# A change to a kernel

A Trainium2 kernel in Tile for eight cores. Each change is traced through the code before it is run; then its result is given, and at the end why.

## The reference

~~~python
import numpy as np
import jax
import jax.numpy as jnp
def _softmax(x, axis=-1):
    return jax.nn.softmax(x, axis=axis)
def _gelu(x):
    return jax.nn.gelu(x, approximate=True)
def _silu(x):
    return jax.nn.silu(x)
def _sigmoid(x):
    return jax.nn.sigmoid(x)
def _layernorm(x, axis=-1, eps=1e-05):
    m = jnp.mean(x, axis=axis, keepdims=True)
    v = jnp.var(x, axis=axis, keepdims=True)
    return (x - m) / jnp.sqrt(v + eps)
def _scatter_add(tgt, idx, src, axis=0):
    return tgt.at[idx].add(src)
def _segment_sum(src, seg, n):
    return jax.ops.segment_sum(src, seg, n)
kernel_name = 'mk_macaron_d1_jaxref_r8_b32a26'
def setup_float32(seed: int=0):
    np.random.seed(seed)
    _w = jnp.asarray
    def _L0_attn_setup():
        import jax, jax.numpy as jnp
        import numpy as np
        D_MODEL = 256
        N_HEADS = 16
        HEAD_DIM = D_MODEL // N_HEADS
        ROPE_THETA = 10000.0
        BATCH = 2
        SEQ_LEN = 256
        def _apply_rope(x):
            S = x.shape[2]
            inv_freq = 1.0 / ROPE_THETA ** (jnp.arange(0, HEAD_DIM, 2, dtype=jnp.float32) / HEAD_DIM)
            t = jnp.arange(S, dtype=jnp.float32)
            freqs = jnp.outer(t, inv_freq)
            cos = jnp.cos(freqs)
            sin = jnp.sin(freqs)
            x1 = x[..., 0::2]
            x2 = x[..., 1::2]
            rot = jnp.stack([x1 * cos - x2 * sin, x1 * sin + x2 * cos], axis=-1)
            return rot.reshape(x.shape)
        key = jax.random.key(0)
        ks = jax.random.split(key, 5)
        scale = 1.0 / np.sqrt(D_MODEL)
        x = jax.random.normal(ks[0], (BATCH, SEQ_LEN, D_MODEL), dtype=jnp.float32)
        Wq = jax.random.normal(ks[1], (D_MODEL, D_MODEL), dtype=jnp.float32) * scale
        Wk = jax.random.normal(ks[2], (D_MODEL, D_MODEL), dtype=jnp.float32) * scale
        Wv = jax.random.normal(ks[3], (D_MODEL, D_MODEL), dtype=jnp.float32) * scale
        Wo = jax.random.normal(ks[4], (D_MODEL, D_MODEL), dtype=jnp.float32) * scale
        return {'x': x, 'Wq': Wq, 'Wk': Wk, 'Wv': Wv, 'Wo': Wo}
    _L0_attn_in = _L0_attn_setup()
    def _L0_ffn_setup():
        import jax, jax.numpy as jnp
        import numpy as np
        EPS = 1e-08
        def _bit_quant(w):
            scale = jnp.maximum(jnp.mean(jnp.abs(w)), EPS)
            w_ternary = jnp.clip(jnp.round(w / scale), -1.0, 1.0)
            return w + jax.lax.stop_gradient(w_ternary - w)
        key = jax.random.key(0)
        k = jax.random.split(key, 5)
        emb, dff = (256, 1024)
        B, S = (4, 256)
        x = jax.random.normal(k[0], (B, S, emb), dtype=jnp.float32)
        w1 = jax.random.normal(k[1], (dff, emb), dtype=jnp.float32) * 0.02
        b1 = jax.random.normal(k[2], (dff,), dtype=jnp.float32) * 0.02
        w2 = jax.random.normal(k[3], (emb, dff), dtype=jnp.float32) * 0.02
        b2 = jax.random.normal(k[4], (emb,), dtype=jnp.float32) * 0.02
        return {'x': x, 'w1': w1, 'b1': b1, 'w2': w2, 'b2': b2}
    _L0_ffn_in = _L0_ffn_setup()
    _d = {'L0_attn_x': _L0_attn_in['x'], 'L0_attn_Wq': _L0_attn_in['Wq'], 'L0_attn_Wk': _L0_attn_in['Wk'], 'L0_attn_Wv': _L0_attn_in['Wv'], 'L0_attn_Wo': _L0_attn_in['Wo'], 'L0_ffn_w1': _L0_ffn_in['w1'], 'L0_ffn_b1': _L0_ffn_in['b1'], 'L0_ffn_w2': _L0_ffn_in['w2'], 'L0_ffn_b2': _L0_ffn_in['b2']}
    _x0 = _d['L0_attn_x']
    _d['L0_attn_x'] = jax.random.normal(jax.random.fold_in(jax.random.key(0), 1), (16, 256, 256), dtype=_x0.dtype)
    del _x0
    return _d
def reference_float32(L0_attn_x, L0_attn_Wq, L0_attn_Wk, L0_attn_Wv, L0_attn_Wo, L0_ffn_w1, L0_ffn_b1, L0_ffn_w2, L0_ffn_b2):
    def _L0_attn_ref(x, Wq, Wk, Wv, Wo):
        import jax, jax.numpy as jnp
        import numpy as np
        D_MODEL = 256
        N_HEADS = 16
        HEAD_DIM = D_MODEL // N_HEADS
        ROPE_THETA = 10000.0
        BATCH = 2
        SEQ_LEN = 256
        def _apply_rope(x):
            S = x.shape[2]
            inv_freq = 1.0 / ROPE_THETA ** (jnp.arange(0, HEAD_DIM, 2, dtype=jnp.float32) / HEAD_DIM)
            t = jnp.arange(S, dtype=jnp.float32)
            freqs = jnp.outer(t, inv_freq)
            cos = jnp.cos(freqs)
            sin = jnp.sin(freqs)
            x1 = x[..., 0::2]
            x2 = x[..., 1::2]
            rot = jnp.stack([x1 * cos - x2 * sin, x1 * sin + x2 * cos], axis=-1)
            return rot.reshape(x.shape)
        B, S, _ = x.shape
        q = (x @ Wq.T).reshape(B, S, N_HEADS, HEAD_DIM).transpose(0, 2, 1, 3)
        k = (x @ Wk.T).reshape(B, S, N_HEADS, HEAD_DIM).transpose(0, 2, 1, 3)
        v = (x @ Wv.T).reshape(B, S, N_HEADS, HEAD_DIM).transpose(0, 2, 1, 3)
        q = _apply_rope(q)
        k = _apply_rope(k)
        scores = jnp.einsum('bhqd,bhkd->bhqk', q, k) / np.sqrt(HEAD_DIM).astype(np.float32)
        causal = jnp.tril(jnp.ones((S, S), dtype=bool))
        scores = jnp.where(causal, scores, -jnp.inf)
        attn = jax.nn.softmax(scores, axis=-1)
        out = jnp.einsum('bhqk,bhkd->bhqd', attn, v)
        out = out.transpose(0, 2, 1, 3).reshape(B, S, N_HEADS * HEAD_DIM)
        return out @ Wo.T
    def _L0_ffn_ref(x, w1, b1, w2, b2):
        import jax, jax.numpy as jnp
        import numpy as np
        EPS = 1e-08
        def _bit_quant(w):
            scale = jnp.maximum(jnp.mean(jnp.abs(w)), EPS)
            w_ternary = jnp.clip(jnp.round(w / scale), -1.0, 1.0)
            return w + jax.lax.stop_gradient(w_ternary - w)
        w1q = _bit_quant(w1)
        w2q = _bit_quant(w2)
        h = jnp.einsum('bsd,fd->bsf', x, w1q) + b1
        h = jax.nn.gelu(h, approximate=False)
        return jnp.einsum('bsf,df->bsd', h, w2q) + b2
    x = L0_attn_x
    x = x + 0.5 * _L0_ffn_ref(_layernorm(x, axis=-1), L0_ffn_w1, L0_ffn_b1, L0_ffn_w2, L0_ffn_b2)
    x = x + _L0_attn_ref(_layernorm(x, axis=-1), L0_attn_Wq, L0_attn_Wk, L0_attn_Wv, L0_attn_Wo)
    x = x + 0.5 * _L0_ffn_ref(_layernorm(x, axis=-1), L0_ffn_w1, L0_ffn_b1, L0_ffn_w2, L0_ffn_b2)
    return x
_drawn_inputs = setup_float32
def setup_float32(seed=0):
    import zlib
    import numpy as np
    out = dict(_drawn_inputs(seed))
    spreads = {}
    factors = {'L0_attn_Wq': 8.0,
     'L0_attn_Wk': 8.0,
     'L0_attn_Wv': 8.0,
     'L0_attn_Wo': 8.0,
     'L0_ffn_b1': 8.0,
     'L0_ffn_b2': 200.0}
    for name, (base, spread) in spreads.items():
        noise = np.random.default_rng([zlib.crc32(name.encode()), seed]).standard_normal(out[name].shape)
        drawn = base * np.exp(spread * noise) if base else spread * noise
        out[name] = jnp.asarray(drawn.astype(out[name].dtype))
    for name, factor in factors.items():
        out[name] = (out[name] * factor).astype(out[name].dtype)
    return out
def setup_inputs():
    return {k: jnp.asarray(v).astype(jnp.bfloat16) for k, v in setup_float32(0).items()}
def reference(**inputs):
    out = reference_float32(**{k: v.astype(jnp.float32) for k, v in inputs.items()})
    return jax.tree.map(lambda v: v.astype(jnp.bfloat16), out)
~~~

## The kernel

This version passes the check below.

~~~python
import numpy as np
import concourse.bass as bass
from concourse import mybir
from concourse.replica_groups import (
    CoreAddress,
    get_dma_mask_from_physical,
    logical_to_physical_core_id,
)
BF = mybir.dt.bfloat16
F16 = mybir.dt.float16
F32 = mybir.dt.float32
I16 = mybir.dt.int16
ACT = mybir.ActivationFunctionType
ALU = mybir.AluOpType
AX = mybir.AxisListType
ET = mybir.EngineType
BIG = 60000.0
C_CS, C_PAD, C_T1, C_T2, C_E, C_END = 0, 32, 96, 128, 160, 672
def input_shard_spec():
    return {"L0_attn_x": (("core_a", "core_b", "hbm"), None, None)}
def _table():
    c = np.zeros((128, C_END), np.float16)
    p = np.arange(128)
    r = p % 32
    e = np.zeros((128, 4, 128))
    for s in range(4):
        e[p, s, 32 * s + r] = BIG
    c[:, C_E:C_END] = e.reshape(128, 512)
    k = np.arange(32)
    c[:, C_T1:C_T2] = np.where(k[None, :] > r[:, None], -BIG, 0.0)
    c[:, C_T2:C_E] = np.where(k[None, :] < r[:, None], -BIG, 0.0)
    inv = 1.0 / 10000.0 ** (np.arange(0, 16, 2, dtype=np.float32) / 16)
    fr = np.outer(np.arange(256, dtype=np.float32), inv).reshape(2, 128, 8).transpose(1, 0, 2)
    c[:, C_CS:C_PAD] = np.stack([np.cos(fr), np.sin(fr)], axis=2).reshape(128, 32)
    pad = np.zeros((128, 2, 2, 16))
    i = np.arange(15)
    for t in range(2):
        blk = (t * 128 + p) // 16
        pad[:, t, 0, 1:] = np.where(blk[:, None] == i[None, :], BIG, 0.0)
        pad[:, t, 1, 0] = 1.0
        pad[:, t, 1, 1:] = np.where(blk[:, None] > i[None, :], -BIG, 0.0)
    c[:, C_PAD:C_T1] = pad.reshape(128, 64)
    return c
def kernel(tc, ins, outs):
    nc = tc.nc
    V, S, G, T = nc.vector, nc.scalar, nc.gpsimd, nc.tensor
    out = outs[0]
    x_in = ins["L0_attn_x"]
    with (
        tc.sbuf_pool(name="cst", bufs=1) as cst,
        tc.sbuf_pool(name="wk", bufs=2) as wk,
        tc.psum_pool(name="ps", bufs=1) as ps,
        tc.manual_schedule(engines={ET.PE, ET.Activation, ET.DVE, ET.Pool, ET.SP}),
    ):
        w1T = cst.tile([128, 2, 1024], BF, name="w1T")
        xt = cst.tile([128, 2, 2, 256], BF, name="xt")
        nc.sync.dma_start(out=xt[:, 0], in_=x_in[0].rearrange("(t p) d -> p t d", p=128))
        nc.sync.dma_start(out=w1T[:], in_=ins["L0_ffn_w1"][:, :], transpose=True)
        w2T = cst.tile([128, 8, 256], BF, name="w2T")
        nc.sync.dma_start(out=w2T[:], in_=ins["L0_ffn_w2"][:, :], transpose=True)
        S.preload_act_table(ACT.Gelu)
        b1r = cst.tile([8, 128], BF, name="b1r")
        nc.scalar.dma_start(out=b1r[:], in_=ins["L0_ffn_b1"][:].rearrange("(c p) -> c p", p=128))
        b2b = cst.tile([128, 256], BF, name="b2b")
        nc.scalar.dma_start(out=b2b[:], in_=ins["L0_ffn_b2"][:].rearrange("(o d) -> o d", o=1).broadcast_to([128, 256]))
        nc.scalar.dma_start(out=xt[:, 1], in_=x_in[1].rearrange("(t p) d -> p t d", p=128))
        ctab = nc.inline_tensor(_table(), name="ctab")
        cf = cst.tile([128, C_E], F16, name="cf")
        nc.scalar.dma_start(out=cf[:], in_=ctab[:, 0:C_E])
        wqkT = cst.tile([128, 2, 2, 256], BF, name="wqkT")
        wvT = cst.tile([128, 2, 256], BF, name="wvT")
        woT = cst.tile([128, 2, 256], BF, name="woT")
        nc.sync.dma_start(out=wqkT[:, :, 0], in_=ins["L0_attn_Wq"][:, :], transpose=True)
        nc.sync.dma_start(out=wqkT[:, :, 1], in_=ins["L0_attn_Wk"][:, :], transpose=True)
        nc.sync.dma_start(out=wvT[:], in_=ins["L0_attn_Wv"][:, :], transpose=True)
        nc.sync.dma_start(out=woT[:], in_=ins["L0_attn_Wo"][:, :], transpose=True)
        cE = cst.tile([128, 4, 128], F16, name="cE")
        nc.sync.dma_start(out=cE[:].rearrange("p s m -> p (s m)"), in_=ctab[:, C_E:C_END])
        onesh = cst.tile([128, 128], F16, name="onesh")
        G.memset(onesh[:], 1.0)
        idt = cst.tile([128, 128], F16, name="idt")
        G.affine_select(out=idt[:], in_=onesh[:], pattern=[[1, 128]], compare_op=ALU.is_equal, fill=0.0, base=0, channel_multiplier=-1)
        idh = idt[:]
        halfh = cst.tile([128, 128], F16, name="halfh")
        G.memset(halfh[:], 0.5)
        idt5 = cst.tile([128, 128], F16, name="idt5")
        G.affine_select(out=idt5[:], in_=halfh[:], pattern=[[1, 128]], compare_op=ALU.is_equal, fill=0.0, base=0, channel_multiplier=-1)
        E = cE
        tri = [cf[:, C_T1:C_T2], cf[:, C_T2:C_E]]
        cs = cf[:, C_CS:C_PAD].rearrange("p (t k i) -> p t k i", t=2, k=2)
        pad = cf[:, C_PAD:C_T1].rearrange("p (t q o e) -> p t q o e", t=2, q=2, o=1)
        warm = cst.tile([128, 256], F16, name="warm")
        V.memset(warm[:], 0.0)
        def warmup(n, dst, start=True):
            for _ in range(n):
                T.matmul(dst, lhsT=warm[:, 0:128], rhs=warm[:, 0 : dst.shape[-1]], start=start, stop=True, skip_group_check=True)
        onef = cst.tile([128, 128], F32, name="onef")
        V.memset(onef[:], 1.0 / 262144.0)
        nop = cst.tile([1, 2], F16, name="nop")
        mhalf = cst.tile([128, 2], F32, name="mhalf")
        G.memset(mhalf[:], -0.5)
        qk = [[cst.tile([128, 2, 16, 32], F16, name=f"qk{b}{t}") for t in range(2)] for b in range(2)]
        vaug = [cst.tile([128, 2, 16, 17], F16, name=f"v{b}") for b in range(2)]
        def pads(b, t):
            G.memset(vaug[b][:, t, :, 16:17], 1.0)
            G.tensor_copy(qk[b][t][:, :, :, 16:32], pad[:, t].broadcast_to([128, 2, 16, 16]))
        def big(name):
            return ps.tile([128, 2, 512], F32, name=name, tag="p1", bufs=2)
        def one(shape, dt, name):
            return ps.tile(shape, dt, name=name, tag="p2", bufs=3)
        def scratch(shape, dt, name):
            return ps.tile(shape, dt, name=name, tag="m", bufs=1)
        mv, rs, st_ = {}, {}, {}
        def ln_a(key, srcs):
            st = wk.tile([128, 2, 6], F32, name="st", tag="st", bufs=2)
            for t in range(2):
                V.bn_stats(out=st[:, t], in_=srcs[t])
            st_[key] = st
        def ln_b(key):
            m = wk.tile([128, 2, 2], F32, name="mv", tag="mv", bufs=3)
            for t in range(2):
                V.bn_aggr(out=m[:, t], in_=st_[key][:, t])
            r = wk.tile([128, 2], F32, name="rs", tag="rs", bufs=3)
            V.tensor_scalar(out=r[:], in0=m[:, :, 1], scalar1=1e-5, scalar2=None, op0=ALU.add)
            G.tensor_tensor(out=r[:], in0=r[:], in1=mhalf[:], op=ALU.pow)
            mv[key], rs[key] = m, r
        xh_, nb_ = {}, {}
        def ln_x(key, t, src, eng=None):
            xh = wk.tile([128, 256], F16, name="xh", tag="xh", bufs=4)
            (eng or V).tensor_scalar(out=xh[:], in0=src, scalar1=mv[key][:, t, 0:1], scalar2=rs[key][:, t : t + 1], op0=ALU.subtract, op1=ALU.mult)
            xh_[key, t] = xh
        def ln_nb(key):
            nb = wk.tile([128, 2], F32, name="nb", tag="nb", bufs=2)
            G.tensor_tensor(out=nb[:], in0=mv[key][:, :, 0], in1=rs[key][:], op=ALU.mult)
            G.tensor_scalar(out=nb[:], in0=nb[:], scalar1=-1.0, scalar2=None, op0=ALU.mult)
            nb_[key] = nb
        def ln_xs(key, t, src):
            xh = wk.tile([128, 256], F16, name="xh", tag="xh", bufs=4)
            S.activation(xh[:], src, ACT.Identity, bias=nb_[key][:, t : t + 1], scale=rs[key][:, t : t + 1])
            xh_[key, t] = xh
        def ln_T(key, t, pT):
            for c in range(2):
                T.transpose(pT[:, c, t * 128 : (t + 1) * 128], xh_[key, t][:, c * 128 : (c + 1) * 128], idh)
        def new_pT():
            return scratch([128, 2, 256], F16, "pT")
        def evac(dst, src, eng):
            if eng == "act":
                S.copy(dst, src)
            else:
                V.tensor_copy(dst, src)
        def new_xT():
            return wk.tile([128, 2, 256], F16, name="xT", tag="xT", bufs=3)
        part, sc = {}, {}
        def absum(w, nm, dve, which):
            flat = w[:].rearrange("p a b -> p (a b)")
            if nm not in part:
                pt = cst.tile([128, 2 if dve else 1], F32, name="part" + nm)
                part[nm] = pt[:]
            pt = part[nm]
            if "d" in which:
                V.tensor_reduce(out=pt[:, 0:1], in_=flat[:, 0:dve], axis=AX.X, op=ALU.add, apply_absolute_value=True)
            if "a" in which:
                junk = wk.tile([128, 2048], BF, name="junk", tag="junk", bufs=1)
                S.activation(junk[:, dve:2048], flat[:, dve:2048], ACT.Abs, accum_out=pt[:, (1 if dve else 0) : (2 if dve else 1)])
        def scale_mm(nm, tot):
            k = part[nm].shape[-1]
            for i in range(k):
                T.matmul(tot, lhsT=onef[:], rhs=part[nm][:, i : i + 1], start=(i == 0), stop=(i == k - 1))
        def scale(nm, tot):
            s = cst.tile([128, 2], F32, name="sc" + nm)
            V.tensor_scalar(out=s[:, 0:1], in0=tot, scalar1=1e-8, scalar2=None, op0=ALU.max)
            V.reciprocal(s[:, 1:2], s[:, 0:1])
            sc[nm] = s
        tmps = {}
        def quant1(nm, i, view, shape):
            tmp = wk.tile(shape, I16, name="tmp", tag="tmp" + nm, bufs=2)
            V.tensor_scalar(out=tmp[:], in0=view, scalar1=sc[nm][:, 1:2], scalar2=1.0, op0=ALU.mult, op1=ALU.min)
            tmps[nm, i] = tmp
        def quant2(nm, i, view, wmul):
            V.tensor_scalar(out=view, in0=tmps[nm, i][:], scalar1=-1.0, scalar2=wmul, op0=ALU.max, op1=ALU.mult)
        def ffn1(i, xT, hT):
            o = one([128, 2, 256], F32, "hp")
            for k in range(2):
                f = 2 * i + k
                for c in range(2):
                    T.matmul(o[:, k], lhsT=w1T[:, c, f * 128 : (f + 1) * 128], rhs=xT[:, c], start=(k == 0 and c == 0), stop=True, skip_group_check=True)
            for k in range(2):
                f = 2 * i + k
                S.activation(hT[:, f], o[:, k], ACT.Gelu, bias=b1[:, f : f + 1])
        def ffn1t(t, i, xT, hT):
            o = one([128, 4, 128], F32, "hq")
            tok = slice(t * 128, (t + 1) * 128)
            for k in range(4):
                f = 4 * i + k
                for c in range(2):
                    T.matmul(o[:, k], lhsT=w1T[:, c, f * 128 : (f + 1) * 128], rhs=xT[:, c, tok], start=(k == 0 and c == 0), stop=True, skip_group_check=True)
            for k in range(4):
                f = 4 * i + k
                S.activation(hT[:, f, tok], o[:, k], ACT.Gelu, bias=b1[:, f : f + 1])
        def ffn2(t, i, rt, hT):
            for f in (2 * i, 2 * i + 1):
                T.matmul(rt, lhsT=hT[:, f, t * 128 : (t + 1) * 128], rhs=w2T[:, f], start=False, stop=True, skip_group_check=True)
        def new_hT():
            return wk.tile([128, 8, 256], F16, name="hT", tag="hT")
        def resid_init(b, rt, with_x):
            for t in range(2):
                T.matmul(rt[t], lhsT=idt5[:], rhs=b2b[:], start=True, stop=True, skip_group_check=True)
            if with_x:
                for t in range(2):
                    T.matmul(rt[t], lhsT=idh, rhs=xt[:, b, t], start=False, stop=True, skip_group_check=True)
        def new_resid(name):
            r = big(name)
            return r, [r[:, 0, 0:256], r[:, 1, 0:256]]
        x1 = [cst.tile([128, 2, 256], F32, name=f"x1_{b}") for b in range(2)]
        x2 = [cst.tile([128, 2, 256], F32, name=f"x2_{b}") for b in range(2)]
        qkT1 = cst.tile([128, 2, 4, 256], F16, name="qkT1")
        kT = [cst.tile([128, 4, 256], F16, name="kT0"), qkT1[:, 1]]
        qT = [cst.tile([128, 4, 256], F16, name="qT0"), qkT1[:, 0]]
        qT2 = [cst.tile([128, 4, 256], F16, name=f"qT2{b}") for b in range(2)]
        pTt = [cst.tile([128, 16, 384], F16, name=f"pT{b}") for b in range(2)]
        qs_, qp_, vp_ = {}, {}, {}
        def qkv_mm(b, t, xT):
            tok = slice(t * 128, (t + 1) * 128)
            qp = one([128, 2, 256], F32, "qp")
            for c in range(2):
                for two in range(2):
                    T.matmul(
                        qp[:, two],
                        lhsT=xT[:, c, tok],
                        rhs=wqkT[:, c].rearrange("p q (h i two) -> p two (q h) i", i=8, two=2)[:, two],
                        start=(c == 0 and two == 0),
                        stop=True,
                        skip_group_check=True,
                    )
            qs = wk.tile([128, 2, 32, 8], F16, name="qs", tag="qs")
            S.copy(qs[:].rearrange("p a h i -> p (a h i)"), qp[:].rearrange("p a n -> p (a n)"))
            qs_[b, t] = qs
        def v_mm(b, t, xT):
            vp = scratch([128, 256], F32, "vp")
            for c in range(2):
                T.matmul(vp[:], lhsT=xT[:, c, t * 128 : (t + 1) * 128], rhs=wvT[:, c], start=(c == 0), stop=(c == 1))
            S.copy(vaug[b][:, t, :, 0:16], vp[:].rearrange("p (h d) -> p h d", d=16))
        def rope(b, t, P, P2):
            t1 = wk.tile([128, 2, 32, 8], F16, name="t1", tag="t1")
            t2 = wk.tile([128, 2, 32, 8], F16, name="t2", tag="t2")
            flat = qs_[b, t][:].rearrange("p a h i -> p (a h) i")
            P.tensor_tensor(out=t1[:].rearrange("p a h i -> p (a h) i"), in0=flat, in1=cs[:, t, 0:1].broadcast_to([128, 64, 8]), op=ALU.mult)
            P.tensor_tensor(out=t2[:].rearrange("p a h i -> p (a h) i"), in0=flat, in1=cs[:, t, 1:2].broadcast_to([128, 64, 8]), op=ALU.mult)
            dst = qk[b][t][:].rearrange("p q h e -> p (q h) e")
            P2.tensor_tensor(out=dst[:, :, 0:8], in0=t1[:, 0], in1=t2[:, 1], op=ALU.subtract)
            P2.tensor_tensor(out=dst[:, :, 8:16], in0=t1[:, 1], in1=t2[:, 0], op=ALU.add)
        def rope2(b, t, P):
            t1 = wk.tile([128, 2, 32, 8], F16, name="t1", tag="t1")
            t2 = wk.tile([128, 2, 32, 8], F16, name="t2", tag="t2")
            flat = qs_[b, t][:].rearrange("p a h i -> p (a h) i")
            V.tensor_tensor(out=t1[:].rearrange("p a h i -> p (a h) i"), in0=flat, in1=cs[:, t, 0:1].broadcast_to([128, 64, 8]), op=ALU.mult)
            P.tensor_tensor(out=t2[:].rearrange("p a h i -> p (a h) i"), in0=flat, in1=cs[:, t, 1:2].broadcast_to([128, 64, 8]), op=ALU.mult)
            dst = qk[b][t][:].rearrange("p q h e -> p (q h) e")
            G.tensor_tensor(out=dst[:, :, 0:8], in0=t1[:, 0], in1=t2[:, 1], op=ALU.subtract)
            G.tensor_tensor(out=dst[:, :, 8:16], in0=t1[:, 1], in1=t2[:, 0], op=ALU.add)
        def rope01():
            rope(0, 1, V, V)
        def transpose_qk(b, t, between, pool=None):
            if pool is None:
                pq = [one([128, 4, 128], F16, "pqq"), one([128, 4, 128], F16, "pqk")]
            else:
                whole = pool([128, 8, 128], F16, "pq")
                pq = [whole[:, 0:4], whole[:, 4:8]]
            flat = qk[b][t][:].rearrange("p q h e -> p (q h e)")
            for q in range(2):
                for g in range(4):
                    T.transpose(pq[q][:, g], flat[:, (4 * q + g) * 128 : (4 * q + g + 1) * 128], idh)
            if between:
                between()
            V.tensor_copy(qT[b][:, :, t * 128 : (t + 1) * 128], pq[0][:, :])
            S.copy(kT[b][:, :, t * 128 : (t + 1) * 128], pq[1][:, :])
        def tri_mask(o, r, which):
            dia = o.rearrange("p (a n) -> p a n", n=128)[:, 0:3:2]
            m = tri[which][r].rearrange("p (a n) -> p a n", a=1).broadcast_to([32, 2, 32])
            for s in range(4):
                T.matmul(dia[:, :, 32 * s : 32 * s + 32], lhsT=E[r, s], rhs=m, start=(s == 0), stop=True, skip_group_check=True)
        def pass1(n, fill=0):
            b, hh = divmod(n, 8)
            g, hf = divmod(hh, 2)
            sp = big("sp")
            warmup(fill, sp[:, 1, 384:512])
            for jj in range(2):
                j = hf * 2 + jj
                tri_mask(sp[:, jj], slice(32 * j, 32 * j + 32), 0)
            for jj in range(2):
                j = hf * 2 + jj
                r = slice(32 * j, 32 * j + 32)
                T.matmul(sp[:, jj, 0:128], lhsT=qT[b][r, g, 0:128], rhs=kT[b][r, g, 0:128], start=False, stop=True, skip_group_check=True)
            for jj in range(2):
                j = hf * 2 + jj
                r = slice(32 * j, 32 * j + 32)
                T.matmul(sp[:, jj, 128:384], lhsT=qT[b][r, g, 128:256], rhs=kT[b][r, g, :], start=False, stop=True, skip_group_check=True)
            h0 = g * 4 + hf * 2
            V.tensor_reduce(out=qk[b][0][:, 0, h0 : h0 + 2, 16], in_=sp[:, :, 0:128], axis=AX.X, op=ALU.max, negate=True)
            V.tensor_reduce(out=qk[b][1][:, 0, h0 : h0 + 2, 16], in_=sp[:, :, 128:384], axis=AX.X, op=ALU.max, negate=True)
        def retrans(n):
            b, hh = divmod(n, 8)
            g = hh // 2
            pq = scratch([128, 256], F16, "pq2")
            for t in range(2):
                flat = qk[b][t][:, 0].rearrange("p h e -> p (h e)")
                T.transpose(pq[:, t * 128 : (t + 1) * 128], flat[:, g * 128 : (g + 1) * 128], idh)
            S.copy(qT2[b][:, g], pq[:])
        def pass2_head(b, h, sp):
            g, j = divmod(h, 4)
            r = slice(32 * j, 32 * j + 32)
            tri_mask(sp, r, 1)
            T.matmul(sp[:, 0:256], lhsT=kT[b][r, g, 0:128], rhs=qT2[b][r, g, :], start=False, stop=True, skip_group_check=True)
            T.matmul(sp[:, 256:384], lhsT=kT[b][r, g, 128:256], rhs=qT2[b][r, g, 128:256], start=False, stop=True, skip_group_check=True)
            S.activation(pTt[b][:, h, :], sp[:, 0:384], ACT.Exp)
        def heads2(n):
            b, hh = divmod(n, 8)
            g, odd = divmod(hh, 2)
            return b, ([4 * g + 2, 4 * g] if odd == 0 else [4 * g + 1, 4 * g + 3])
        def pass2(n, which=(0, 1), dummy=0):
            b, hs = heads2(n)
            for i in which:
                sp = one([128, 512], F32, "sp2")
                warmup(dummy, sp[:, 384:512])
                pass2_head(b, hs[i], sp[:])
        def pass2_big(n):
            b, hs = heads2(n)
            sp = big("sp2b")
            for i in range(2):
                pass2_head(b, hs[i], sp[:, i])
        o_s = {}
        def av_mm(b, t, op, heads):
            pT = pTt[b]
            for h in heads:
                if t == 0:
                    T.matmul(op[:, h], lhsT=pT[:, h, 0:128], rhs=vaug[b][:, 0, h], start=(h == 0), stop=True, skip_group_check=True)
                else:
                    T.matmul(op[:, h], lhsT=pT[:, h, 128:256], rhs=vaug[b][:, 0, h], start=(h == 0), stop=True, skip_group_check=True)
                    T.matmul(op[:, h], lhsT=pT[:, h, 256:384], rhs=vaug[b][:, 1, h], start=False, stop=True, skip_group_check=True)
        def av_norm(b, t, op):
            rc = wk.tile([128, 16, 1], F32, name="rc", tag="rc")
            V.reciprocal(rc[:], op[:, :, 16:17])
            o = wk.tile([128, 16, 16], F16, name="o", tag="o")
            V.tensor_tensor(out=o[:], in0=op[:, :, 0:16], in1=rc[:].broadcast_to([128, 16, 16]), op=ALU.mult)
            o_s[b, t] = o
        def wo_T(b, eng):
            oT_p = scratch([128, 2, 2, 128], F16, "oTp")
            for t in range(2):
                of = o_s[b, t][:].rearrange("p h d -> p (h d)")
                for c in range(2):
                    T.transpose(oT_p[:, t, c], of[:, c * 128 : (c + 1) * 128], idh)
            oT = wk.tile([128, 2, 2, 128], F16, name="oT", tag="oT")
            evac(oT[:], oT_p[:], eng)
            o_s[b] = oT
        def wo(b):
            oT = o_s[b]
            wp = scratch([128, 2, 256], F32, "wp")
            for t in range(2):
                for c in range(2):
                    T.matmul(wp[:, t], lhsT=oT[:, t, c], rhs=woT[:, c], start=(t == 0 and c == 0), stop=True, skip_group_check=True)
            V.tensor_tensor(out=x2[b][:], in0=wp[:], in1=x1[b][:], op=ALU.add)
        b1 = cst.tile([128, 8], F32, name="b1")
        xT1 = [new_xT(), new_xT()]
        hT = [new_hT(), new_hT()]
        xT2 = [new_xT(), new_xT()]
        x_0, x_1 = [[xt[:, b, t] for t in range(2)] for b in range(2)]
        wps = one([128, 2, 256], F32, "wps")
        warmup(21, wps[:, 0])
        ln_a((1, 0), x_0)
        ln_b((1, 0))
        sm = one([128, 16], F32, "sm")
        T.matmul(sm[:, 0:8], lhsT=b1r[:], rhs=idh[0:8, 0:8], start=True, stop=True)
        for t in range(2):
            ln_x((1, 0), t, x_0[t])
        absum(w1T, "w1", 640, "da")
        V.tensor_copy(b1[:], sm[:, 0:8])
        pT = new_pT()
        for t in range(2):
            ln_T((1, 0), t, pT)
        S.copy(xT1[0][:], pT[:])
        absum(w2T, "w2", 640, "a")
        rr = [new_resid("res0"), new_resid("res1")]
        resid_t, resid = [r[0] for r in rr], [r[1] for r in rr]
        ln_a((1, 1), x_1)
        resid_init(0, resid[0], True)
        scale_mm("w1", sm[:, 8:9])
        resid_init(1, resid[1], True)
        scale("w1", sm[:, 8:9])
        warmup(8, wps[:, 0])
        qa, qb, qc = [w1T[:, :, a:b] for a, b in ((0, 256), (256, 512), (512, 1024))]
        quant1("w1", 0, qa, [128, 2, 256])
        quant1("w1", 1, qb, [128, 2, 256])
        quant2("w1", 0, qa, 1.0)
        quant2("w1", 1, qb, 1.0)
        absum(w2T, "w2", 640, "d")
        quant1("w1", 2, qc, [128, 2, 512])
        ln_b((1, 1))
        quant2("w1", 2, qc, 1.0)
        G.tensor_scalar(out=wqkT[:, :, 0], in0=wqkT[:, :, 0], scalar1=0.25, scalar2=None, op0=ALU.mult)
        for b in range(2):
            for t in range(2):
                pads(b, t)
        ffn1(0, xT1[0], hT[0])
        ffn1(1, xT1[0], hT[0])
        sm2 = scratch([128, 1], F32, "sm2")
        scale_mm("w2", sm2[:])
        scale("w2", sm2[:])
        ffn1(2, xT1[0], hT[0])
        ffn1(3, xT1[0], hT[0])
        quant1("w2", 0, w2T[:, 0:4], [128, 4, 256])
        quant1("w2", 1, w2T[:, 4:8], [128, 4, 256])
        quant2("w2", 0, w2T[:, 0:4], 0.5)
        quant2("w2", 1, w2T[:, 4:8], 0.5)
        for t in range(2):
            ln_x((1, 1), t, x_1[t])
        for i in range(3):
            for t in range(2):
                ffn2(t, i, resid[0][t], hT[0])
        pT = new_pT()
        for t in range(2):
            ln_T((1, 1), t, pT)
        V.tensor_copy(xT1[1][:], pT[:])
        for t in range(2):
            ffn2(t, 3, resid[0][t], hT[0])
        for i in range(4):
            ffn1(i, xT1[1], hT[1])
        ln_a((2, 0), resid[0])
        ln_b((2, 0))
        for t in range(2):
            ln_x((2, 0), t, resid[0][t])
        for t in range(2):
            ffn2(t, 0, resid[1][t], hT[1])
        pTs = [scratch([128, 2, 256], F16, "pT"), one([128, 2, 256], F16, "pT")]
        ffn2(0, 1, resid[1][0], hT[1])
        for t in range(2):
            ln_T((2, 0), t, pTs[t])
            V.tensor_copy(xT2[0][:, :, t * 128 : (t + 1) * 128], pTs[t][:, :, t * 128 : (t + 1) * 128])
            if t == 0:
                ffn2(1, 1, resid[1][1], hT[1])
        S.copy(x1[0][:], resid_t[0][:, :, 0:256])
        for t in range(2):
            ffn2(t, 2, resid[1][t], hT[1])
        qkv_mm(0, 0, xT2[0])
        for t in range(2):
            ffn2(t, 3, resid[1][t], hT[1])
        qkv_mm(0, 1, xT2[0])
        ln_a((2, 1), resid[1])
        ln_b((2, 1))
        ln_nb((2, 1))
        rope(0, 0, V, V)
        for t in range(2):
            v_mm(0, t, xT2[0])
        S.copy(x1[1][:], resid_t[1][:, :, 0:256])
        for t in range(2):
            ln_xs((2, 1), t, x1[1][:, t])
        transpose_qk(0, 0, rope01)
        pT = new_pT()
        for t in range(2):
            ln_T((2, 1), t, pT)
        V.tensor_copy(xT2[1][:], pT[:])
        transpose_qk(0, 1, None)
        qkv_mm(1, 0, xT2[1])
        qkv_mm(1, 1, xT2[1])
        rope2(1, 0, G)
        pass1(0)
        rope2(1, 1, G)
        pass1(1)
        for t in range(2):
            v_mm(1, t, xT2[1])
        S.preload_act_table(ACT.Exp)
        pass1(2)
        retrans(0)
        pass1(3)
        ot = [[cst.tile([128, 256], BF, name=f"ot{b}{t}") for t in range(2)] for b in range(2)]
        recv = [[cst.tile([128, 8, 256], BF, name=f"recv{b}{t}") for t in range(2)] for b in range(2)]
        def step(n, extra=None):
            pass1(n + 4)
            pass2(n, (0,))
            if n % 2:
                retrans(n + 1)
            if extra:
                extra()
            pass2(n, (1,))
        step(0)
        step(1)
        for t in range(2):
            nc.sync.dma_start(
                out=qkT1[:, :, :, t * 128 : (t + 1) * 128].rearrange("p q g n -> p (q g) n"),
                in_=qk[1][t][:].rearrange("p q h e -> p (q h e)"),
                transpose=True,
            )
        step(2)
        step(3)
        for n in range(4, 10):
            step(n)
        G.tensor_copy(nop[:], qkT1[0:1, 0, 0, 127:256:128])
        with tc.collective(replica_groups=[list(range(8))], shared_outs=[r[:] for rb in recv for r in rb], sems=4) as cc:
            xT3 = [new_xT(), new_xT()]
            hT = [new_hT(), new_hT()]
            def opair(name):
                o = big(name)
                return [o[:, t, 0:272].rearrange("p (h d) -> p h d", d=17) for t in range(2)]
            def av1(lo, hi):
                for t in range(2):
                    av_mm(1, t, op1[t], range(lo, hi))
            op00 = scratch([128, 16, 17], F32, "op00")
            step(10, lambda: av_mm(0, 0, op00, range(16)))
            av_norm(0, 0, op00)
            step(11)
            pass2(12)
            op01 = opair("op01")[0]
            retrans(14)
            pass2(13)
            av_mm(0, 1, op01, range(16))
            av_norm(0, 1, op01)
            pass2(14)
            wo_T(0, "dve")
            pass2(15)
            S.preload_act_table(ACT.Gelu)
            wo(0)
            op1 = opair("op1")
            av1(0, 8)
            r3t = [big("r30"), None]
            r3 = [[r3t[0][:, t, 0:256] for t in range(2)], None]
            def fill(n):
                warmup(n, r3t[0][:, 1, 256:512], False)
            av1(8, 16)
            resid_init(0, r3[0], False)
            ln_a((3, 0), [x2[0][:, t] for t in range(2)])
            ln_b((3, 0))
            for t in range(2):
                av_norm(1, t, op1[t])
            fill(7)
            wo_T(1, "act")
            for t in range(2):
                ln_x((3, 0), t, x2[0][:, t])
            fill(2)
            pT = one([128, 2, 256], F16, "pT")
            for t in range(2):
                ln_T((3, 0), t, pT)
            V.tensor_copy(xT3[0][:], pT[:])
            wo(1)
            ffn1(0, xT3[0], hT[0])
            ov = out[:, :, :].rearrange("(r b) (t p) d -> p r b t d", p=128, b=2)
            def send(b, ts):
                for arm in tc.SwitchCoreId([ET.Pool, ET.SP]):
                    rank = arm.logical % 8
                    l0 = arm.logical - rank
                    if rank != 0:
                        tgt = logical_to_physical_core_id(l0, arm.node_id_4)
                        ca = CoreAddress.from_physical(tgt)
                        mask = get_dma_mask_from_physical(arm.pa.phys, tgt)
                        for t in ts:
                            cc.remote_dma(recv[b][t][:, rank], ot[b][t][:], remote_sem=cc.sems[2 * b + t], pid=ca.pnc, routing_id=ca.rid, dma_engine_mask=mask)
                    else:
                        if b == 0:
                            cc.wait_entry_barrier(synchronizes=[r[:] for rb in recv for r in rb])
                        tot = 0
                        for r in range(1, 8):
                            src = logical_to_physical_core_id(l0 + r, arm.node_id_4)
                            tot += bin(get_dma_mask_from_physical(src, arm.pa.phys)).count("1")
                        for t in ts:
                            nc.sync.dma_start(out=ov[:, 0, b, t], in_=ot[b][t][:])
                        for t in ts:
                            cc.wait_inc(cc.sems[2 * b + t], tot, acquire=[recv[b][t][:]])
                            nc.sync.dma_start(out=ov[:, 1:8, b, t], in_=recv[b][t][:, 1:8])
            ffn1(1, xT3[0], hT[0])
            ffn1(2, xT3[0], hT[0])
            ln_a((3, 1), [x2[1][:, t] for t in range(2)])
            ln_b((3, 1))
            ffn1(3, xT3[0], hT[0])
            for i in range(3):
                for t in range(2):
                    ffn2(t, i, r3[0][t], hT[0])
            pT = new_pT()
            for t in range(2):
                ln_x((3, 1), t, x2[1][:, t])
            for t in range(2):
                ln_T((3, 1), t, pT)
            V.tensor_copy(xT3[1][:], pT[:])
            for t in range(2):
                ffn2(t, 3, r3[0][t], hT[0])
            for t in range(2):
                V.tensor_tensor(out=ot[0][t][:], in0=r3[0][t], in1=x2[0][:, t], op=ALU.add)
            send(0, [0, 1])
            r3[1] = [big("r31")[:, 0, 0:256], scratch([128, 256], F32, "r31b")[:]]
            ffn1t(0, 0, xT3[1], hT[1])
            resid_init(1, r3[1], False)
            ffn1t(0, 1, xT3[1], hT[1])
            ffn1t(1, 0, xT3[1], hT[1])
            for i in range(4):
                ffn2(0, i, r3[1][0], hT[1])
            V.tensor_tensor(out=ot[1][0][:], in0=r3[1][0], in1=x2[1][:, 0], op=ALU.add)
            send(1, [0])
            ffn1t(1, 1, xT3[1], hT[1])
            for i in range(4):
                ffn2(1, i, r3[1][1], hT[1])
            V.tensor_tensor(out=ot[1][1][:], in0=r3[1][1], in1=x2[1][:, 1], op=ALU.add)
            send(1, [1])
~~~

## The check

Each version is built for the chip and then run in the instruction-level simulator with its race detector on. The run must end, and the outputs must be finite and agree with the reference within bounds. A version can fail by a data race, a semaphore race, a deadlock, NaN or inf, wrong values, a read of memory that it has not written, or a refusal by the build. The simulator fills memory that was never written with NaN and refuses most reads of bytes that still belong to an earlier tile. Tile gives a tile its slot at its first write; tiles of one tag take their slots in the order in which the code first writes them, while other ready work may be reordered; a deadlock over slots is found when the kernel is built.

## Change 1, to the kernel above

~~~diff
--- before.py
+++ after.py
@@ -217,7 +217,8 @@
         kT = [cst.tile([128, 4, 256], F16, name="kT0"), qkT1[:, 1]]
         qT = [cst.tile([128, 4, 256], F16, name="qT0"), qkT1[:, 0]]
         qT2 = [cst.tile([128, 4, 256], F16, name=f"qT2{b}") for b in range(2)]
-        pTt = [cst.tile([128, 16, 384], F16, name=f"pT{b}") for b in range(2)]
+        pTt = [[cst.tile([128, 2, 384], F16, name=f"pT{b}{n}") for n in range(8)] for b in range(2)]
+        pTh = {}
         qs_, qp_, vp_ = {}, {}, {}
         def qkv_mm(b, t, xT):
             tok = slice(t * 128, (t + 1) * 128)
@@ -306,37 +307,40 @@
                 flat = qk[b][t][:, 0].rearrange("p h e -> p (h e)")
                 T.transpose(pq[:, t * 128 : (t + 1) * 128], flat[:, g * 128 : (g + 1) * 128], idh)
             S.copy(qT2[b][:, g], pq[:])
-        def pass2_head(b, h, sp):
+        def pass2_head(b, h, sp, dst, mask):
             g, j = divmod(h, 4)
             r = slice(32 * j, 32 * j + 32)
-            tri_mask(sp, r, 1)
-            T.matmul(sp[:, 0:256], lhsT=kT[b][r, g, 0:128], rhs=qT2[b][r, g, :], start=False, stop=True, skip_group_check=True)
+            if mask:
+                tri_mask(sp, r, 1)
+            T.matmul(sp[:, 0:256], lhsT=kT[b][r, g, 0:128], rhs=qT2[b][r, g, :], start=not mask, stop=True, skip_group_check=True)
             T.matmul(sp[:, 256:384], lhsT=kT[b][r, g, 128:256], rhs=qT2[b][r, g, 128:256], start=False, stop=True, skip_group_check=True)
-            S.activation(pTt[b][:, h, :], sp[:, 0:384], ACT.Exp)
+            S.activation(dst, sp[:, 0:384], ACT.Exp)
+            pTh[b, h] = dst
         def heads2(n):
             b, hh = divmod(n, 8)
             g, odd = divmod(hh, 2)
             return b, ([4 * g + 2, 4 * g] if odd == 0 else [4 * g + 1, 4 * g + 3])
-        def pass2(n, which=(0, 1), dummy=0):
+        def causal(d, heads):
+            for i in heads:
+                v = d[:, i].rearrange("p (a n) -> p a n", n=128)[:, 0:3:2]
+                G.affine_select(out=v, in_=v, pattern=[[0, 2], [1, 128]], compare_op=ALU.is_ge, fill=0.0, base=0, channel_multiplier=-1)
+        def pass2(n, which=(0, 1)):
             b, hs = heads2(n)
+            dst = pTt[b][n % 8]
             for i in which:
                 sp = one([128, 512], F32, "sp2")
-                warmup(dummy, sp[:, 384:512])
-                pass2_head(b, hs[i], sp[:])
-        def pass2_big(n):
-            b, hs = heads2(n)
-            sp = big("sp2b")
-            for i in range(2):
-                pass2_head(b, hs[i], sp[:, i])
+                pass2_head(b, hs[i], sp[:], dst[:, i], n == 15)
+                if n < 15:
+                    causal(dst, [i])
         o_s = {}
         def av_mm(b, t, op, heads):
-            pT = pTt[b]
             for h in heads:
+                pT = pTh[b, h]
                 if t == 0:
-                    T.matmul(op[:, h], lhsT=pT[:, h, 0:128], rhs=vaug[b][:, 0, h], start=(h == 0), stop=True, skip_group_check=True)
+                    T.matmul(op[:, h], lhsT=pT[:, 0:128], rhs=vaug[b][:, 0, h], start=(h == 0), stop=True, skip_group_check=True)
                 else:
-                    T.matmul(op[:, h], lhsT=pT[:, h, 128:256], rhs=vaug[b][:, 0, h], start=(h == 0), stop=True, skip_group_check=True)
-                    T.matmul(op[:, h], lhsT=pT[:, h, 256:384], rhs=vaug[b][:, 1, h], start=False, stop=True, skip_group_check=True)
+                    T.matmul(op[:, h], lhsT=pT[:, 128:256], rhs=vaug[b][:, 0, h], start=(h == 0), stop=True, skip_group_check=True)
+                    T.matmul(op[:, h], lhsT=pT[:, 256:384], rhs=vaug[b][:, 1, h], start=False, stop=True, skip_group_check=True)
         def av_norm(b, t, op):
             rc = wk.tile([128, 16, 1], F32, name="rc", tag="rc")
             V.reciprocal(rc[:], op[:, :, 16:17])
~~~

### Trace

1. The diff, hunk by hunk.
   - Hunk 1: `pTt` becomes 2 x 8 tiles of [128, 2, 384] F16, and a dict `pTh` appears.
   - Hunk 2, `pass2_head`: the triangle mask becomes optional, `start=not mask`, and Exp writes `dst`.
   - Hunk 2, `causal`: a new Pool `affine_select`, in place on SBUF.
   - Hunk 2, `pass2`: drops `dummy`, passes `n == 15` as the mask flag and calls `causal` for n < 15. `pass2_big` goes.
   - Hunk 2, `av_mm`: reads `pTh[b, h]`.

2. Space and names. The old tiles take 2 x 16 x 384 x 2 = 24576 bytes per partition. The new ones take 16 x 2 x 384 x 2 = 24576. The names `pT00` to `pT17` are distinct. Growth is zero.

3. Does every head reach `pTh` before `av_mm` reads it? `heads2(0)` gives heads 2, 0; `heads2(1)` gives 1, 3; `heads2(7)` gives 13, 15. `step(0)` to `step(7)` fill b = 0 with n = 0..7. `step(10)` calls `av_mm(0, 0, ...)` after that. `av1(0, 8)` needs n = 8..11, done by `step(11)`; `av1(8, 16)` needs n = 12..15, done by `pass2(15)`. Slot `n % 8` holds two heads and each is written once by Exp. `pT[:, 0:128]`, `128:256` and `256:384` match the old columns.

4. PSUM start bits. `sp` is [128, 512] F32, one whole bank. With `mask` False the first matmul covers columns 0:256 with `start=True`. The Trainium skill's PSUM page says `first_mm` clears the written bits of the whole 2 KiB bank over the quadrants written. The output has 128 partitions, so all four are cleared. The second matmul covers 256:384 with `start=False`, finds clear bits and overwrites. Exp reads 0:384 only, so the lost `warmup` matters to nothing; `dummy` was 0 in every call. For n = 15 `tri_mask` still starts the bank with `s == 0`.

5. Geometry of the select. `v` is blocks 0 and 2 of three 128-column blocks: keys 0..127 by queries 0..127, then keys 128..255 by queries 128..255. Partition p is the key, n the query. The pattern `[[0, 2], [1, 128]]` with multiplier -1 keeps n - p >= 0, which is query >= key. For p = 5 columns 0..4 become 0.0; for p = 127 only column 127 survives. Block 1 (keys 0..127, queries 128..255) is wholly causal. The operand is SBUF, so Pool may touch it, and each partition is read and written by its own core.

6. Ordering. Exp on ACT writes, Pool rewrites, PE reads: all three go through tile accesses that Tile orders. Program order on Pool puts the selects for n = 4..9 before `G.tensor_copy(nop[:], ...)`, which waits for the transposing DMAs issued after `step(1)`. The selects for n = 10..14 follow it. Those DMAs read `qk[1]`, prepared before `step(0)` on queues that do not wait for these selects. Pool's later `pow` in `ln_b((3, 0))` comes after the selects, and no select waits for it. No cycle appears.

7. What does Exp see now where the triangle mask is absent? Is the upper part already masked inside the score matmul? `pad` gives each query before the last block BIG at its own 16-token block index and each key -BIG where `blk > i`. A key in a later 16-token block than the query therefore gets -3.6e9, and Exp gives 0. Within one 16-token block nothing masks keys later than the query; `tri_mask` used to do that.

8. How large are those entries? Column 16 of the query holds the negated maximum from `pass1`, where `tri_mask(sp[:, jj], ..., 0)` is still applied. It is thus the maximum over causal keys only, and a later key in the block can exceed it. The layer-normed input has unit variance; Wq and Wk have deviation 8/16 = 0.5, so q and k entries have deviation 0.5 x sqrt(256) = 8. The score sums 16 products of deviation 64 and is scaled by 0.25: 64 x 4 x 0.25 = 64. Query 0 has one causal key, so its maximum is its own score. Its 15 unmasked later keys differ from that by a deviation of about 64 x sqrt(2) = 90.

9. The result of Exp. F16 holds at most 65504, that is exp of about 11.1; FP32 overflows at about 88.7. Differences of 90 and more are common over 256 positions, 16 heads and two batches. The Trainium skill's ScalarE page says the table maps out-of-range inputs to a saturation result, without giving its value for large positive arguments here. Even a finite FP32 result of e^50 does not fit F16. The write to `dst` would therefore hold inf in the first `pass2(0)`, unless the conversion saturates, which the skill does not state.

10. Does the inf survive? `causal` covers exactly those positions (key > query in blocks 0 and 2) and sets 0.0. If the select is a true choice, `av_mm` multiplies zeros and the output is right. If it multiplied by a mask, inf x 0 would give NaN in both sums. The printed lines use `affine_select` elsewhere only on finite tiles such as `onesh`, so they do not settle that. Either way a non-finite value is written on the way, where the old mask gave exp(-3.6e9) = 0.

11. Precision of the kept entries. They have the same scores less the same maximum, at most about 0, so they stay near or below 1. The denominator comes from the ones column of `vaug` after the select and is unchanged.

12. Weighing. Buffers, bits, indices and ordering close. What remains is Exp on unmasked later keys within 16-token blocks: the arguments pass 11.1 on every schedule, so `dst` receives inf from `pass2(0)` onward. Only a check that ignores intermediate infinities, together with a select that truly chooses, would let it through. The forecast is a failure by inf on the way, with a pass as the main alternative.

Verdict before the run: it produces NaN or inf (chance of passing: 40 in 100).

### Result

The version produced NaN or inf.

~~~text
concourse.bass_interp.WorkerFailure: Worker process crashed during simulation: 1 (exit code 1), 2 (exit code 1), 3 (exit code 1), 4 (exit code 1), 5 (exit code 1), 6 (exit code 1), 7 (exit code 1), 8 (exit code 1)
Worker 1 raised bass_rust.NonfiniteError: dt.float32@sp2_618_set:[[512, 128], [1, 384]]_acted has 10 nonfinite elements, 0.020345052083333336%
(The other workers' errors are in this exception's `raised`, and on stderr.)
~~~

## Trying a fix

Steps 7 to 9 found it: `sp2_618` with [1, 384] is `sp[:, 0:384]` entering Exp, and 10 of its 49152 float32 results (0.0203%) are nonfinite. A cap must precede `S.activation`; `causal` comes too late.

~~~diff
--- before.py
+++ after.py
@@ -315,4 +315,7 @@
             T.matmul(sp[:, 0:256], lhsT=kT[b][r, g, 0:128], rhs=qT2[b][r, g, :], start=not mask, stop=True, skip_group_check=True)
             T.matmul(sp[:, 256:384], lhsT=kT[b][r, g, 128:256], rhs=qT2[b][r, g, 128:256], start=False, stop=True, skip_group_check=True)
+            if not mask:
+                dia = sp.rearrange("p (a n) -> p a n", n=128)[:, 0:3:2]
+                V.tensor_scalar(out=dia, in0=dia, scalar1=8.0, scalar2=None, op0=ALU.min)
             S.activation(dst, sp[:, 0:384], ACT.Exp)
             pTh[b, h] = dst
~~~

Capped at 8.0, Exp gives at most about 2981, finite in F32 and F16. Causal scores exceed zero only by F16 rounding of the maximum, so none changes, and `causal` zeroes the rest. The cap is in place, one PSUM input, F32 output, before the last use of `sp`, so no space or slot cycle is added. The select's pattern with step 0 has not yet been shown to run; that is the main remaining risk. Chance of passing: 88 in 100.

The patched version passed the check.

The run confirms that a cap before Exp removes the overflow and that the select with `[[0, 2], [1, 128]]` works; it was not run on a chip. The patch cures the fault and keeps the triangle mask off TensorE for n < 15. It gives up the direct step from score matmul to Exp on 30 heads, which now wait for Vector. The cause's "A cap must precede" is too strong: `tri_mask(sp, r, 1)` before Exp would also bound the scores.

## Why change 1 failed

The rule comes from the message: the simulator rejects a nonfinite activation result in float32, even where a later instruction would overwrite it. Before the change `tri_mask(sp, r, 1)` ran ahead of every Exp, so the maximum from `pass1` covered every score left unmasked.

On a chip only the checker objects as far as the printed lines show: `causal` is written to replace those entries by 0.0 before `av_mm` reads them. That the select discards an inf is likely, not run.

The trace in hindsight. The forecast was right. Steps 7 and 8 decided it, and their 64 and 90 recount correctly.

Steps 9 and 12 place the deciding inf one stage late. Step 12 says "the arguments pass 11.1 on every schedule, so `dst` receives inf". The reported overflow is in the float32 result, before the F16 `dst`, and needs an argument above about 88.7.

Step 9's "in the first `pass2(0)`" is a guess: the message gives a tile name, no n.

The failing run settles the doubt whether a check ignores intermediate infinities only for an activation's float32 result: there it does not. Step 10's doubt, whether the select discards an inf, stays open, since the patched version hands the select finite values only. Its pass bears out steps 3 to 6 on buffers, start bits, the select's geometry and ordering.

To carry over. When a mask moves from before Exp to after it, check whether the subtracted maximum still bounds every score that Exp sees, and compare the largest excess with about 88.7, where float32 exp overflows, and, where the destination is F16, also with about 11.1, above which the result exceeds 65504.
